# A change to a kernel

A Trainium2 kernel in raw Bass. Each change is traced through the code before it is run; then its result is given, and at the end why.

## The inputs

The reference program's inputs, by name, type and shape:

~~~text
x: float32 [4, 256, 128]
ctx_1024: float32 [4, 512, 128]
mask_Bx1xSxS2_ik1: int32 [4, 1, 256, 512]
mask_BxS2_bf1: bool [4, 512]
mask_Bx1xSxS2_bf0: bool [4, 1, 256, 512]
L0_attn_Wq: float32 [128, 128]
L0_attn_Wk: float32 [128, 128]
L0_attn_Wv: float32 [128, 128]
L0_attn_Wo: float32 [128, 128]
L0_attn_lambda_q1: float32 [8]
L0_attn_lambda_k1: float32 [8]
L0_attn_lambda_q2: float32 [8]
L0_attn_lambda_k2: float32 [8]
L0_xattn_W_fc: float32 [128, 128]
L0_xattn_b_fc: float32 [128]
L0_ffn_w_router: float32 [8, 128]
L0_ffn_W1: float32 [8, 512, 128]
L0_ffn_b1: float32 [8, 512]
L0_ffn_W2: float32 [8, 128, 512]
L0_ffn_b2: float32 [8, 128]
L0_ffn_Ws1: float32 [512, 128]
L0_ffn_bs1: float32 [512]
L0_ffn_Ws2: float32 [128, 512]
L0_ffn_bs2: float32 [128]
L1_attn_W_qkv: float32 [128, 384]
L1_attn_b_qkv: float32 [384]
L1_attn_W_out: float32 [128, 128]
L1_attn_b_out: float32 [128]
L1_attn_w_sur: float32 [128]
L1_attn_b_sur: float32 []
L1_attn_threshold: float32 []
L1_xattn_Wq: float32 [128, 128]
L1_xattn_bq: float32 [128]
L1_xattn_Wk: float32 [128, 128]
L1_xattn_bk: float32 [128]
L1_xattn_Wv: float32 [128, 128]
L1_xattn_bv: float32 [128]
L1_xattn_Wo: float32 [128, 128]
L1_xattn_bo: float32 [128]
L1_ffn_Wr: float32 [128, 8]
L1_ffn_Wg: float32 [8, 128, 256]
L1_ffn_Wu: float32 [8, 128, 256]
L1_ffn_Wd: float32 [8, 256, 128]
L1_ffn_Sg: float32 [128, 256]
L1_ffn_Su: float32 [128, 256]
L1_ffn_Sd: float32 [256, 128]
L2_attn_in_proj_weight: float32 [384, 128]
L2_attn_in_proj_bias: float32 [384]
L2_attn_gamma: float32 [1, 1, 384]
L2_attn_linear_alpha: float32 [1, 1, 128]
L2_attn_linear_gamma: float32 [1, 1, 128]
L2_attn_out_proj_weight: float32 [128, 128]
L2_attn_out_proj_bias: float32 [128]
L2_xattn_w_concat: float32 [128, 128]
L2_ffn_w_gate: float32 [352, 128]
L2_ffn_w_up: float32 [352, 128]
L2_ffn_w_down: float32 [128, 352]
L3_attn_queries: float32 [128, 128]
L3_xattn_wq_w: float32 [128, 128]
L3_xattn_wq_b: float32 [128]
L3_xattn_wk_w: float32 [128, 128]
L3_xattn_wk_b: float32 [128]
L3_xattn_wv_w: float32 [128, 128]
L3_xattn_wv_b: float32 [128]
L3_xattn_wo_w: float32 [128, 128]
L3_xattn_wo_b: float32 [128]
L3_xattn_ln_g: float32 [128]
L3_xattn_ln_b: float32 [128]
L3_ffn_router_w: float32 [8, 128]
L3_ffn_w1: float32 [8, 512, 128]
L3_ffn_b1: float32 [8, 512]
L3_ffn_w2: float32 [8, 128, 512]
L3_ffn_b2: float32 [8, 128]
~~~

## The kernel

This version passes the check below. Parts that the changes do not touch are left out, as marked.

~~~python
from contextlib import ExitStack
import numpy as np
import concourse.bass as bass
from concourse import mybir
ALU = mybir.AluOpType
ACT = mybir.ActivationFunctionType
AX = mybir.AxisListType.X
F32 = mybir.dt.float32
BF16 = mybir.dt.bfloat16
I32 = mybir.dt.int32
U8 = mybir.dt.uint8
P = 128
B, S, S2, E = 4, 256, 512, 128
H, D = 16, 8
TPB = S // P
NT = B * TPB
NC = B * S2 // P
TOK = B * S
CTX = B * S2
PAIRS = H // 2
SLOT = 64
COLS = 32
# ... lines 23 to 25 left out
BLOCKS = len(QUERY_PARTS)
ROW_MASK = BLOCKS * D
ROW_MAX = ROW_MASK + 1
K_SCORE = ROW_MASK + 1
K_EXP = ROW_MAX + 3
TWO_ONES = float(np.array([0x3F803F80], np.uint32).view(np.float32)[0])
BIG = float(2 ** 66)
# ... lines 33 to 61 left out
KEEP_AT, KEEP_N = columns([
# ... lines 63 to 72 left out
ROW_AT, ROW_N = columns([
# ... lines 74 to 78 left out
FFN_N = 9 * FH + 9 * FJ * E
A0, X0, A1, X1, X2 = "L0a", "L0x", "L1a", "L1x", "L2x"
ORDER = ["L0a", "L0x", "L0f", "L1a", "L1x", "L1f", "L2a", "L2x"]
LEAD = {A0: 12, X0: 20, X1: 20, X2: 20}
PERIOD = {A0: 8, X0: 16, X1: 16, X2: 16}
STEPS = {A0: 32, X0: 64, X1: 64, X2: 64}
STEP0 = {A0: 0, X0: 32, X1: 96, X2: 160}
BATCH0 = {A0: 0, X0: 4, X1: 8, X2: 12}
GROUP0 = {A0: 0, X0: 16, A1: 32, X1: 48, X2: 64}
SUM0 = {A0: 0, X0: 16, X1: 80, X2: 144}
USE = {A0: 0, X0: 1, A1: 2, X1: 3, X2: 4}
OVERLAP = 36
def head_slot(h):
    return h % 2 * SLOT, h // 2
# ... lines 93 to 97 left out
tail = sorted((close_slot(X2, b) + at, b, st) for st, at in CHAIN for b in range(B))
tail = [(st, b) for _, b, st in tail]
L2_ORDER = [("L2a", 0), ("L2a", 1), ("L2x", 0), ("L2x", 1), ("L2a", 2), ("L2x", 2), ("L2a", 3), ("L2x", 3)]
front = [(st, b) for st in ORDER[:6] for b in range(B)] + L2_ORDER
VAR_AT = order_of(front + tail)
NORM_AT = order_of(front + [p for p in tail if p[0] != "L3x-inner"])
TURNS = [("L2f", 7), ("L3a", 20), ("L3x", 27), ("L3f", 36)]
turned_tail = sorted((close_slot(X2, b) + at, b, st) for st, at in TURNS for b in range(B))
TURN_AT = order_of(front + [(st, b) for _, b, st in turned_tail])
BEFORE = {"L2f": "L2x", "L3a": "L2f", "L3x": "L3a", "L3f": "L3x"}
X_AT = order_of([(st, b) for st in ("L0a", "L0x", "L1a", "L1x", "L2a") for b in range(B)]
                + [(BEFORE[st], b) for st, b in tail if st in BEFORE])
BIAS_AT = order_of([(st, b) for st in ("L0x", "L1a", "L1x", "L2a") for b in range(B)])
CLOSE_AT = order_of([(st, b) for st in ("L0a", "L0x", "L1a", "L1x", "L2a", "L2x") for b in range(B)])
PROJ_AT = order_of([("L1x", b) for b in range(B)] + [("L3x", b) for b in range(B)])
# ... lines 113 to 119 stand in the diff
F2_N = 2 * F2J * P + F2
F2_AT = 27 * 2 * P
N2 = TPB * F2
F2_HID0 = 108
F2_UP0 = 144
CTX_AT = {0: [("keys", 0), ("keys", 1)], 1: [("keys", 2), ("keys", 3)], 2: [("values", 0), ("values", 1)], 7: []}
CTX_AT.update({3 + b: [("kv", 2 * b), ("kv", 2 * b + 1)] for b in range(B)})
CTX_AT[5] += [("values", 2), ("values", 3)]
CTX_STEPS = [step for u in range(2 * B) for step in CTX_AT[u]]
CTX_STEP = {step: n for n, step in enumerate(CTX_STEPS)}
CTX_BIAS = order_of([step for step in CTX_STEPS if step[0] != "keys"])
EARLY_X1 = 16
EARLY_X2 = 5
TAIL1 = 86
L1F_UNITS = 2 * (NE + 1)
# ... lines 135 to 151 left out
def build(nc, d, out, ctx):
    def sb(name, shape, dt=F32):
        return ctx.enter_context(nc.sbuf_tensor(name, shape, dt))
    def semaphore(name):
        return ctx.enter_context(nc.semaphore(name))
    pe, dve, act, pool, sp = nc.tensor, nc.vector, nc.scalar, nc.gpsimd, nc.sync
    x = sb("x", [P, NT, E])
    xn = sb("xn", [P, NT, E])
    xnT = sb("xnT", [P, TOK])
    qT = sb("qT", [P, TOK])
    q_stack = sb("q_stack", [P, B, PAIRS, S], BF16)
    self_stack = sb("self_stack", [P, PAIRS, TOK], BF16)
    ctx_stack = sb("ctx_stack", [P, PAIRS, CTX], BF16)
    parts = sb("parts", [P, 3, TOK], BF16)
    ffn_w = sb("ffn_w", [P, FFN_N])
    keep = sb("keep", [P, KEEP_N])
    rows = sb("rows", [P, ROW_N])
# ... lines 169 to 174 left out
    stats = sb("stats", [P, NT, 6])
    mv = sb("mv", [P, NT, 2])
    rstd = sb("rstd", [P, NT])
    mx = sb("mx", [P, B, 2, PAIRS, TPB])
    mparts = sb("mparts", [P, 2, 3, TPB * PAIRS], BF16)
    mT = sb("mT", [96, B, P], BF16)
    rsum = sb("rsum", [P, 2, TPB, GROUP])
    gates = sb("gates", [P, NT, NE + 1])
# ... lines 183 to 192 left out
    spike = sb("spike", [P, NT])
    cm = sb("cm", [P, NT])
    def kp(name, lo=0, n=None):
        a, w = KEEP_AT[name]
        return keep[:, a + lo:a + lo + (w - lo if n is None else n)]
    def rw(name):
        a, w = ROW_AT[name]
        return rows[:, a:a + w]
    def l0w(name):
        a, w = L0A_AT[name]
        return ffn_w[:, a:a + w]
    def wk(lo, n):
        return work[:, lo:lo + n]
# ... lines 206 to 218 left out
    outT = wk(11776, 2 * S).rearrange("p (g t) -> p g t", g=2)
    key_parts = [wk(at, 384).bitcast(BF16).rearrange("p (s t) -> p s t", s=3) for at in (11392, 7000)]
    kT = xn[:].rearrange("p t f -> p (t f)")
    rope_tmp = wk(7400, S)
    rope_sq = wk(7656, TPB * E)
    l0a_tmp = wk(7912, 2 * TPB * GROUP * DV0).rearrange("p (g c) -> p g c", g=2)
    VA0_N = NT * H0 * (DV0 + 1)
    va0 = ffn_w[:, L0A_N:L0A_N + VA0_N + COLS]
    va0_tiles = va0[:, 0:VA0_N].rearrange("p (t h e) -> p t h e", t=NT, h=H0)
    ROOM_AT = L0A_N + VA0_N + COLS
    c_parts = ffn_w[:, ROOM_AT:ROOM_AT + 3072].bitcast(BF16).rearrange("p (s t) -> p s t", s=3)
    ctxT2 = ffn_w[:, 2048:4096]
    kx = ffn_w[:, 4096:6144]
    kx_parts = ffn_w[:, 6144:9216].bitcast(BF16).rearrange("p (s t) -> p s t", s=3)
    vx_buf = ffn_w[:, 0:8 * VA].rearrange("p (g c) -> p g c", g=2)
# ... lines 234 to 240 stand in the diff
    self_flat = self_stack[:].rearrange("p h t -> p (h t)").bitcast(I32)
    mask3 = self_flat[:, 0:NT * S2 // 4].rearrange("p (t k) -> p t k", t=NT)
    l1_parts = mparts[:].rearrange("p a s c -> p (a s c)")[:, 0:48].rearrange("p (s c) -> p s c", s=3)
    l1_mT = mT[0:48, 0:2, :]
    pts = {A0: [wk(8192 + i * 1024, 1024).rearrange("p (a k q) -> p a k q", a=2, k=2) for i in range(3)],
           X0: [wk(4096 + i * 1024, 1024).rearrange("p (a k q) -> p a k q", a=2, k=2) for i in range(7)]}
    pts[X1] = pts[X2] = pts[X0]
    gatesT = parts[:].rearrange("p s t -> p (s t)").bitcast(F32)[0:NE + 1, 0:TOK]
    ps_s = [ctx.enter_context(nc.psum_tensor(f"ps_s{i}", [P, 2, 512], F32)) for i in range(2)]
    ps_e = [ctx.enter_context(nc.psum_tensor(f"ps_e{i}", [P, 512], F32)) for i in range(2)]
    ps_v = ctx.enter_context(nc.psum_tensor("ps_v", [P, 512], F32))
    ps_m = ctx.enter_context(nc.psum_tensor("ps_m", [P, 512], F32))
    bank = {"e0": ps_e[0][:], "e1": ps_e[1][:], "v": ps_v[:], "m": ps_m[:],
            "h0": ps_s[0][:, 0, :], "h1": ps_s[0][:, 1, :]}
    q_scr = nc.dram_tensor("q_scr", (B, BLOCKS, E, S), BF16)
    k_scr = nc.dram_tensor("k_scr", (B, BLOCKS, E, S), BF16)
    c_scr = nc.dram_tensor("c_scr", (BLOCKS, E, CTX), BF16)
# ... lines 258 to 260 left out
    (d_x, d_ident, d_keep, d_l0a, d_ctx, d_bf, d_rows, d_mk, d_b2, d_ones, d_mrow, d_raw,
     d_cwrite, d_kxwrite, d_lam, d_cfill, d_vload, d_mask3, d_w, d_w1, d_w2, d_w3, d_out) = (
        semaphore("dma_" + n) for n in (
            "x", "ident", "keep", "l0a", "ctx", "bf", "rows", "mk", "b2", "ones", "mrow", "raw",
            "cwrite", "kxwrite", "lam", "cfill", "vload", "mask3", "w", "w1", "w2", "w3", "out"))
    d_vx = [semaphore(f"dma_vx{i}") for i in range(2)]
    d_qwrite, d_kwrite, d_qfill, d_kfill, d_maxrow = ([semaphore(f"dma_{n}{b}") for b in range(B)]
                                                      for n in ("qwrite", "kwrite", "qfill", "kfill", "maxrow"))
    v_step, a_step, g_step = semaphore("dve_step"), semaphore("act_step"), semaphore("pool_step")
    norm_var, norm_root, norm_out, norm_turned, norm_T, bias_added = (
        semaphore("norm_" + n) for n in ("var", "root", "out", "turned", "T", "bias"))
    proj_ps, proj_T, map_T, q_split, k_split = (
        semaphore(n) for n in ("proj_ps", "proj_T", "map_T", "q_split", "k_split"))
    score_ps, maxed, exp_ps, exped, summed, lifted, turned, weighed = (
        semaphore(n) for n in ("score_ps", "maxed", "exp_ps", "exped", "summed", "lifted", "turned", "weighed"))
    max_split, max_ps, max_T = semaphore("max_split"), semaphore("max_ps"), semaphore("max_T")
    closed, close_ps, close_T, out_ps, x_done = (
        semaphore(n) for n in ("closed", "close_ps", "close_T", "out_ps", "x_done"))
    rms_var, rms_root, rope_ps, roped, v0_ps, v0_done, lam_sum, lam_exp, consts = (
        semaphore(n) for n in ("rms_var", "rms_root", "rope_ps", "roped", "v0_ps", "v0_done", "lam_sum",
                               "lam_exp", "consts"))
    rope_k, mask_row, vx_set = semaphore("rope_k"), semaphore("mask_row"), semaphore("vx_set")
    ctx_ps, ctx_done, gram_ps, gram_done, ctx_bias, c_split, kx_split, far_done, farT_ps, farT_done = (
        semaphore(n) for n in ("ctx_ps", "ctx_done", "gram_ps", "gram_done", "ctx_bias", "c_split", "kx_split",
                               "far_done", "farT_ps", "farT_done"))
    route_ps, route_in, route_exp, gated, gate_ps, gate_T, bias_ps, bias_x = (
        semaphore(n) for n in ("route_ps", "route_in", "route_exp", "gated", "gate_ps", "gate_T", "bias_ps",
                               "bias_x"))
    up_ps, silu_done, hidden, down_ps, down_x, up3_ps, hidden3 = (
        semaphore(n) for n in ("up_ps", "silu_done", "hidden", "down_ps", "down_x", "up3_ps", "hidden3"))
    qkv_ps, qkv_done = semaphore("qkv_ps"), semaphore("qkv_done")
    near_ps, near_min, root_ps, clamped, squared, rooted, rooted_s, added, added_s, logged, far_log, least_sq = (
        semaphore("l1_" + n) for n in ("near_ps", "near_min", "root_ps", "clamped", "squared", "rooted",
                                       "rooted_s", "added", "added_s", "logged", "far_log", "least_sq"))
    shift_ps, shifted, weight, l1_split, l1_mps, l1_max, map_half, sum1, map_in, map_sum, map_root, mapped, map_T_ps, spike_e, v1_done = (
        semaphore("l1_" + n) for n in ("shift_ps", "shifted", "weight", "split", "mps", "max", "map_half", "sum1", "map_in", "map_sum", "map_root",
# ... lines 297 to 299 left out
    l3_ps, l3_gram, l3_mix, l3_kv, l3_kvT, x_inner = (
        semaphore("l3_" + n) for n in ("ps", "gram", "mix", "kv", "kvT", "inner"))
# ... lines 302 to 306 left out
    def w1_of(st, e, j):
        if st == "L0f":
            return ffn_w[:, (e * FJ + j) * P:(e * FJ + j + 1) * P]
        if e < L3F_OWN:
            return ffn_w[:, (e * FJ + j) * P:(e * FJ + j + 1) * P]
        return ctx_flat[:, ((e - L3F_OWN) * FJ + j) * P:((e - L3F_OWN) * FJ + j + 1) * P]
    def w2_of(st, e, j):
        at = (e * FJ + j) * E
        if st == "L0f":
            return ffn_w[:, 9 * FH + at:9 * FH + at + E]
        if e < L3F_OWN:
            return ffn_w[:, L3F_OWN * FH + at:L3F_OWN * FH + at + E]
        at = ((NE - L3F_OWN) * FJ + (e - L3F_OWN) * FJ + j) * E
        return ctx_flat[:, at:at + E]
# ... lines 321 to 331 left out
        before = {"L0x": "L0a", "L0f": "L0x", "L1x": "L1a", "L1f": "L1x", "L2x": "L2a", "L2f": "L2x",
                  "L3a": "L2f", "L3x": "L3a", "L3f": "L3x"}[st]
# ... lines 334 to 336 left out
    def hid_unit(st, u):
        if st == "L1f":
            return wk(u % 3 * F1J * 512, F1J * 512).rearrange("p (j t) -> p j t", j=F1J)
        return wk((4096 if st == "L3f" else 0) + u % 3 * FJ * 512, FJ * 512).rearrange("p (j t) -> p j t", j=FJ)
    l1_rows = ctx_flat[:, 2048:3072].rearrange("p (t c) -> p t c", t=4)
    l1_sq = ctx_flat[:, 4096:5120]
    l1_c0 = ctx_flat[:, 5120:5120 + UH * WIDE].rearrange("p (h c) -> p h c", h=UH)
    l1_qkv = [part.rearrange("p (t c) -> p t c", t=4) for part in (ctx_flat[:, 0:4 * QKV_N], wk(9216, 4 * QKV_N))]
    rows_bank = ["v", "m", "e0", "e1"]
    l1_c = [wk(i * UH * WIDE, UH * WIDE).rearrange("p (h c) -> p h c", h=UH) for i in range(2)]
    l1_s = wk(2 * UH * WIDE, UH * WIDE).rearrange("p (h c) -> p h c", h=UH)
    l2_qkv = self_stack[:].rearrange("p h t -> p (h t)").bitcast(F32)[:, 1024:1024 + NT * 3 * E] \
        .rearrange("p (t c) -> p t c", t=NT)
    f2_raw = ffn_w[:, F2_AT:F2_AT + F2_N]
    gT, uT, dT = (ffn_w[:, F2_AT + F2_N + i * F2J * P:F2_AT + F2_N + (i + 1) * F2J * P] for i in range(3))
    f4 = {"x": (0, S), "h": (0, N2), "w": (4096, F2_N)}
    hbuf = wk(2112, N2)
    hT = [wk(2912 + i * F2J * P, F2J * P) for i in range(TPB)]
    l3_gram_buf = wk(3680, E)
    l3_mix_buf = wk(3808, E)
    def f4_work(kind):
# ... lines 358 to 360 left out
        return [wk(at + i * n, n) for i in range(2)] + [wk(sc_at, nb), wk(sc_at + nb, nb)]
# ... lines 362 to 364 left out
    def route_tmp(i):
        flat = parts[:].rearrange("p s t -> p (s t)").bitcast(F32)
        return flat[:, TOK + i * NT * NE:TOK + (i + 1) * NT * NE].rearrange("p (t e) -> p t e", e=NE)
    l1_aux = [ctx_flat[:, 3072 + i * 128:3200 + i * 128] for i in range(8)]
# ... lines 369 to 371 left out
    def l2_scores(s):
        return wk(L2_SCORE[s], (s + 1) * TPB * H)
# ... lines 374 to 376 left out
        if use in (A0, "L2a"):
# ... lines 378 to 380 left out
    def tensor_program():
# ... lines 382 to 403 left out
        def turn_max(use, b, tile):
            n = BATCH0[use] + b + 1
# ... lines 406 to 409 left out
            free[f"s{i}"] = (max_T, n)
# ... lines 411 to 432 left out
        def exps_of(use, h, parity, half):
            b, pair, unit = (h // 8, h % 8, 0) if use == A0 else (h // 16, h // 2 % 8, h % 2)
            nk, stack = (S, self_stack) if use == A0 else (S2, ctx_stack)
            p0, k = parity * SLOT, 2 * unit + half
            name = f"e{parity}"
            if half == 0:
                claim(name)
                if use == X0:
                    pe.matmul(bank[name], ident_b[:], far_k[:, b, k:k + 2, :].rearrange("p k q -> p (k q)"),
                              start=True, stop=False, skip_group_check=True)
            m = pe.matmul(bank[name][:, half * S:(half + 1) * S],
                          stack[p0:p0 + K_EXP, pair, b * nk + k * P:b * nk + (k + 1) * P],
                          q_stack[p0:p0 + K_EXP, b, pair, :], start=use != X0, stop=True,
                          skip_group_check=use == X0)
            if half == 1:
                n = 2 * (STEP0[use] + h) + parity + 1
                m.then_inc(exp_ps, 1)
                free[name] = (exped, n)
        def scores_of(use, h, parity, i):
            p0 = parity * SLOT
            if use == A0:
                b, pair = divmod(h, 8)
                for q in range(TPB):
                    m = pe.matmul(ps_s[i][:, parity, q * S:(q + 1) * S],
                                  q_stack[p0:p0 + K_SCORE, b, pair, q * P:(q + 1) * P],
                                  self_stack[p0:p0 + K_SCORE, pair, cols(b)], start=True, stop=True)
                return m
            b, pair, part = h // 16, h // 2 % 8, h % 2
            return pe.matmul(ps_s[i][:, parity, :], q_stack[p0:p0 + K_SCORE, b, pair, part * P:(part + 1) * P],
                             ctx_stack[p0:p0 + K_SCORE, pair, b * S2:(b + 1) * S2], start=True, stop=True)
        def pair_step(use, t, tile):
            h = t - LEAD[use]
            exps, scores = 0 <= h < STEPS[use], t < STEPS[use]
            if exps and h % PERIOD[use] == 0:
                pe.wait_ge(d_maxrow[h // PERIOD[use]], 32 * (BATCH0[use] // 4 + 1))
# ... lines 468 to 509 left out
        def context_step(kind, g):
# ... lines 511 to 514 left out
            if kind == "keys":
# ... lines 516 to 535 left out
        def turn_mask(b):
            claim("m")
            if b == 0:
                pe.wait_ge(far_done, NT)
            ps = ps_m[:].bitcast(BF16)
            for k in range(S2 // P):
                for q in range(TPB):
                    m = pe.transpose(ps[:, (k * TPB + q) * P:(k * TPB + q + 1) * P],
                                     far_q[:, b * TPB + q, k * P:(k + 1) * P], ident_b[:])
# ... lines 545 to 552 left out
        def l0a_slot(t):
# ... lines 554 to 561 left out
                sums(A0, g, 0, 2 * g + 1, TPB, l0a_values)
                sums(A0, g, 1, 2 * g + 1, TPB, l0a_values).then_inc(summed, 1)
                free["v"] = (lifted, GROUP0[A0] + g + 1)
            g, odd = divmod(t - 15, 2)
            if not odd and 0 <= g < 16:
                turn_group(A0, g, ring)
            for b in range(B):
                at = t - close_slot(A0, b)
                if at == 3:
                    turn_close(A0, b)
                if at == 4:
                    project_out(A0, b, l0w("oT"), ring)
                if at == 7:
                    turn_norm("L0x", b)
            if t == 10:
# ... lines 577 to 583 stand in the diff
            if t == LEAD[use] + 4:
                pe.wait_ge(d_vload, 16 * {X0: 1, X1: 2, X2: 3}[use])
            if t < STEPS[use] + LEAD[use]:
                pair_step(use, t, tile)
            if t % 16 == 1 and t > 1 and t < 80:
                turn_max(use, (t - 17) // 16, tile)
            g, k = divmod(t - LEAD[use] - 4, 4)
            if 0 <= g < 16:
                m = sums(use, g, k, 4 * g + 2 + k // 2, 4, cross_values)
                m.then_inc(summed, 1)
                free["v"] = (lifted, GROUP0[use] + g + 1)
            g, rest = divmod(t - LEAD[use] - 8, 4)
            if rest == 0 and 0 <= g < 16:
                turn_group(use, g, tile)
            for b in range(B):
# ... lines 599 to 709 left out
        def swiglu_up(u, j):
# ... lines 711 to 716 left out
            for part, name in enumerate(SWIGLU_BANKS[j]):
                claim(name)
                at = ((part * 9 + e) * F1J + j) * P
                pe.matmul(bank[name], ffn_w[:, at:at + P], xnT[:, g * 512:(g + 1) * 512],
                          start=True, stop=True).then_inc(up_ps, 1)
                free[name] = (silu_done, n + 1) if part == 0 else (hidden, HID0["L1f"] + n + 1)
        def swiglu_down(u):
# ... lines 724 to 728 left out
            for i in range(4):
                for j in range(F1J):
                    at = (18 * F1J + e * F1J + j) * P
                    m = pe.matmul(ps_e[0][:, i * P:(i + 1) * P], hid[:, j, i * P:(i + 1) * P], ffn_w[:, at:at + P],
# ... lines 733 to 815 left out
        def l1_near(u, j, tile):
# ... lines 817 to 821 left out
            for c0, n, q in ((0, P, 0), (P, S, 1)):
                for a in range(2):
                    p0 = a * SLOT
                    pe.matmul(ps_s[i][:, a, c0:c0 + n], q_stack[p0:p0 + ROW_MASK, b, pair, q * P:(q + 1) * P],
                              self_stack[p0:p0 + ROW_MASK, pair, b * S:b * S + n], start=True, stop=False,
# ... lines 827 to 833 left out
        def l1_roots(u, j, tile):
            b, half = divmod(u, 2)
            i, pair = tile(), half * 4 + j
            for k in range(TPB):
                for a in range(2):
                    p0 = a * SLOT
                    m = pe.matmul(ps_s[i][:, a, k * S:WIDE if k else S],
                                  self_stack[p0:p0 + ROW_MASK, pair, b * S + k * P:b * S + (k + 1) * P],
                                  q_stack[p0:p0 + ROW_MASK, b, pair, k * P:S], start=True, stop=True)
# ... lines 843 to 863 left out
        def l1_shift(u):
            pe.wait_ge(l1_max, u + 1)
            for j in range(4):
                i = ring()
                for a in range(2):
                    for q, cols_ in ((0, (0,)), (1, (P, S))):
                        at = (a * 4 + j) * TPB + q
                        for c0 in cols_:
                            pe.matmul(ps_s[i][:, a, c0:c0 + P], pick_b[0:48, at:at + 1].broadcast_to([48, P]),
# ... lines 873 to 903 left out
        def l1_turn_rows(b):
# ... lines 905 to 907 left out
            for part in range(2):
                for i in range(TPB):
                    m = pe.transpose(bank[name][:, part * S + i * P:part * S + (i + 1) * P],
                                     l1_rows[:, b % 2 * TPB + i, part * E:(part + 1) * E], ident)
# ... lines 912 to 1056 left out
        pe.wait_ge(d_ones, 96)
        for t in range(OVERLAP + LAST[X0]):
            if t < LAST[A0]:
                l0a_slot(t)
            if t == OVERLAP:
                pe.wait_ge(d_keep, 16)
            if t >= OVERLAP:
                cross_slot(X0, t - OVERLAP, kp("L0x_fcT"), "L0f")
# ... lines 1065 to 1080 left out
    def scalar_program():
# ... lines 1082 to 1096 left out
            act.wait_ge(close_ps, CLOSE_AT[use, b])
            act.activation(qT[:, cols(b)], ps_m[:, 0:S], ACT.Copy).then_inc(close_T, 1)
        def exps(use, h):
            pt = pts[use][h % len(pts[use])]
            for parity in range(2):
                act.wait_ge(exp_ps, 2 * (STEP0[use] + h) + parity + 1)
                if parity == 0:
                    pt_free(use, h)
                act.activation(pt[:, parity, :, :].rearrange("p k q -> p (k q)"), bank[f"e{parity}"],
                               ACT.Exp).then_inc(exped, 1)
        def pt_free(use, h):
            before = h - len(pts[use])
            if before < 0:
                return
            if use == A0:
# ... lines 1112 to 1117 stand in the diff
                act.wait_ge(consts, 1)
            act.activation(va0_tiles[:, b * TPB:(b + 1) * TPB, :, 0:DV0],
                           ps_v[:, 0:S].rearrange("p (q h e) -> p q h e", q=TPB, h=H0), ACT.Copy).then_inc(v0_done, 1)
        def context_step(kind, g):
            n = CTX_STEP[kind, g]
            ps = ps_e[n % 2][:]
            act.wait_ge(ctx_ps, n + 1)
            if kind == "keys":
                m = act.activation(kx[:, g * 512:(g + 1) * 512], ps, ACT.Identity, bias=kp("L1x_bk"))
            elif kind == "values":
                if g == 0:
                    act.wait_ge(vx_set, 1)
                if g >= 2:
                    act.wait_ge(d_vx[g % 2], 16)
                m = act.activation(vx_buf[:, g % 2, :].rearrange("p (g e) -> p g e", e=D + 1)[:, :, 0:D],
                                   ps.rearrange("p (g e) -> p g e", e=D), ACT.Copy)
            else:
                if g % 2 == 0 and g > 0:
                    act.wait_ge(gram_ps, g // 2)
                m = act.activation(kv[:, g % 2 * 2:g % 2 * 2 + 2, :].rearrange("p t c -> p (t c)"), ps, ACT.Copy)
            m.then_inc(ctx_done, 1)
        def l0a_slot(t):
            g, odd = divmod(t - 15, 2)
            if not odd and 0 <= g < 16:
                lift(A0, g, SUM0[A0] + g + 1)
            for b in range(B):
                at = t - close_slot(A0, b)
                if at == 4:
# ... lines 1146 to 1151 stand in the diff
            if 0 <= t - 12 < 32:
                exps(A0, t - 12)
            if t == 10:
                l0a_values_of(3)
        def cross_slot(use, t, following):
            g, rest = divmod(t - LEAD[use] - 8, 4)
            if rest == 0 and 0 <= g < 16:
                lift(use, g, SUM0[use] + 4 * g + 4)
            for b in range(B):
                at = t - close_slot(use, b)
                if at == 3:
# ... lines 1163 to 1168 stand in the diff
            act.wait_ge(farT_ps, b + 1)
            if b == 0:
                act.wait_ge(c_split, 4)
            act.activation(far_k[:, b, :, :].rearrange("p k q -> p (k q)"), ps_m[:].bitcast(BF16),
                           ACT.Copy).then_inc(farT_done, 1)
        def route(st, g=0, ts=slice(0, NT)):
            p_ = route_tmp(0)[:, ts]
            act.wait_ge(route_in, ROUTE_AT[st] + g)
            act.activation(p_, p_, ACT.Exp).then_inc(route_exp, 1)
        def gelu(st, u, j):
            n_exp = EXPERTS[st]
            e = u % n_exp
            n = FJ * u + j
            if u >= 3 and j == 0:
                g0, e0 = divmod(u - 3, n_exp)
# ... lines 1184 to 1294 left out
        def turned_rows(b):
            act.wait_ge(map_T_ps, b + 1)
            for part, dst in enumerate((qT, kT)):
                act.activation(dst[:, cols(b)], bank[rows_bank[b]][:, part * S:(part + 1) * S], ACT.Copy).then_inc(map_T, 1)
# ... lines 1299 to 1398 left out
        act.dma_start(keep[:, 0:P], d["keep"][:, 0:P]).then_inc(d_ident, 16)
        act.dma_start(ffn_w[:, 0:L0A_N], d["l0a"][:, :]).then_inc(d_l0a, 16)
# ... lines 1401 to 1407 left out
        for t in range(OVERLAP + LAST[X0]):
            if t < LAST[A0]:
                l0a_slot(t)
            if t >= OVERLAP:
                cross_slot(X0, t - OVERLAP, "L0f")
            if t - OVERLAP in (2, 6, 10, 14):
                turn_mask((t - OVERLAP) // 4)
        act.wait_ge(d_keep, 16)
# ... lines 1416 to 1427 left out
    def vector_program():
# ... lines 1429 to 1451 left out
        def scaled(src, st, b):
            dve.wait_ge(norm_root, VAR_AT[st, b])
            for t in tiles(b):
                dst, value = xn[:, t, :], src[:, t, :]
                if st in (X0, X2):
# ... lines 1457 to 1480 left out
        def greatest(use, t, tile):
# ... lines 1482 to 1488 left out
            else:
                b, pair, part = t // 16, t // 2 % 8, t % 2
                if use == X0:
                    for parity in range(2):
                        m = dve.tensor_tensor_reduce(ps_s[i][:, parity, :], ps_s[i][:, parity, :],
                                                     far_q[:, b * TPB + part, :], 1.0, -3e38, ALU.add, ALU.max,
                                                     mx[:, b, parity, pair, part:part + 1])
                else:
                    m = dve.tensor_reduce(mx[:, b, :, pair, part], ps_s[i][:], AX, ALU.max, negate=True)
# ... lines 1498 to 1500 left out
        def split_max(use, b, n):
            col = mx[:, b, :, :, :].rearrange("p a h q -> p a (h q)")
            dve.wait_ge(maxed, n)
            if use == X0:
# ... lines 1505 to 1509 left out
        def turned_max(use, b, tile):
            i = tile()
            if BATCH0[use]:
                dve.wait_ge(d_maxrow[b], 32 * (BATCH0[use] // 4))
            dve.wait_ge(max_ps, BATCH0[use] + b + 1)
            dve.tensor_copy(mT[:, b, :], ps_s[i][0:96, 0, 0:64].bitcast(BF16)).then_inc(max_T, 1)
# ... lines 1516 to 1520 left out
        def normalise(b, g, ps, scale):
# ... lines 1522 to 1525 left out
            if scale is not None:
                for q in range(TPB):
                    t = b * TPB + q
                    m = dve.scalar_tensor_tensor(o[:, q], heads[:, q, :, 0:D], scale[:, t:t + 1],
                                                 rs[:, q].unsqueeze(2).broadcast_to([P, GROUP, D]), ALU.mult, ALU.mult)
                return m
            return dve.tensor_tensor(o, heads[:, :, :, 0:D], rs.unsqueeze(3).broadcast_to([P, TPB, GROUP, D]), ALU.mult)
        def l0a_weigh(gg):
# ... lines 1534 to 1542 left out
            dve.tensor_tensor(tmp, heads[:, :, :, 0:DV0], rs.unsqueeze(3).broadcast_to([P, TPB, GROUP, DV0]),
# ... lines 1544 to 1556 left out
        def l0a_close(b):
# ... lines 1558 to 1560 left out
            dve.tensor_tensor(heads, heads, l0a_ss[:].unsqueeze(2).broadcast_to([P, TPB * H0, DV0]),
                              ALU.mult).then_inc(closed, 1)
        def add_out(use, b, ps, post=None):
# ... lines 1564 to 1566 left out
            if post is not None:
                settle(dve.tensor_tensor(by_tile(ps), by_tile(ps), post.unsqueeze(1).broadcast_to([P, TPB, E]), ALU.mult))
# ... lines 1569 to 1593 left out
        def lambdas():
            dve.wait_ge(d_lam, 16)
# ... lines 1596 to 1606 left out
        def cross_slot(use, t, following, tile=ring):
            if t == 0 and use == X0:
                dve.wait_ge(far_done, NT)
# ... lines 1610 to 1626 left out
        def wide(a):
            return a.unsqueeze(2).broadcast_to([P, a.shape[1], NE])
        def route_first(st, g=0, ts=slice(0, NT), ps=bank["e0"]):
            lg = ps[:, 0:NT * NE].rearrange("p (t e) -> p t e", e=NE)[:, ts]
# ... lines 1631 to 1634 left out
        def route_rest(st, eps, g=0, ts=slice(0, NT)):
            sm, r = route_views(ts)
            p_, eq, o1, o2, c = sm[0:5]
            rev = kp("rev").unsqueeze(1).broadcast_to([P, p_.shape[1], NE])
# ... lines 1639 to 1642 left out
            for o, top in ((o1, r[2]), (o2, r[3])):
                settle(dve.tensor_reduce(top, p_, AX, ALU.max))
                settle(dve.tensor_tensor(eq, p_, wide(top), ALU.is_equal))
                settle(dve.tensor_tensor(eq, eq, rev, ALU.mult))
                settle(dve.tensor_reduce(r[4], eq, AX, ALU.max))
                settle(dve.tensor_tensor(o, rev, wide(r[4]), ALU.is_equal))
# ... lines 1649 to 1821 left out
        def f4_steps(src, kind, steps, done):
# ... lines 1823 to 1825 left out
            def wide(t):
                return t.unsqueeze(2).broadcast_to([P, f4[kind][1] // FP4_BLOCK, FP4_BLOCK])
            for i in steps:
# ... lines 1829 to 1836 left out
                elif i == 4:
                    settle(dve.tensor_scalar(big.bitcast(I32), v.bitcast(I32), EXPONENT_BITS, None, ALU.bitwise_and))
# ... lines 1839 to 1879 left out
        def map_rows(b):
# ... lines 1881 to 1886 left out
            for i in range(lo, lo + TPB):
                for part in range(2):
                    m = dve.tensor_tensor(rows_by_head(l1_rows[:, i, part * E:(part + 1) * E]),
                                          by_head(u[:, i, part * E:(part + 1) * E]),
                                          factor[:, i, part, :, :].unsqueeze(3).broadcast_to([P, PAIRS, 2, D]), ALU.mult)
            settle(m)
            for part in range(2):
                first = l1_rows[:, lo:lo + TPB, part * E:(part + 1) * E] \
                    .rearrange("p t (two d h) -> p t two d h", two=2, d=D)[:, :, :, 0, :]
                m = dve.tensor_copy(first, times[:, part, lo:lo + TPB])
# ... lines 1897 to 1903 left out
        def l1_take(b, i):
            dve.wait_ge(qkv_ps, b + 1)
            dve.tensor_tensor(l1_qkv[b // 2][:, b % 2 * TPB:(b % 2 + 1) * TPB, :], ps_s[i][:, :, 0:QKV_N],
                              rw("L1a_bqkv").unsqueeze(1).broadcast_to([P, TPB, QKV_N]), ALU.add).then_inc(qkv_done, 1)
# ... lines 1908 to 2022 left out
        def l2_take(b, i):
            dve.wait_ge(qkv_ps, B + b + 1)
            dve.tensor_tensor(l2_qkv[:, b * TPB:(b + 1) * TPB, :], ps_s[i][:, :, 0:3 * E],
                              rw("L2a_bin").unsqueeze(1).broadcast_to([P, TPB, 3 * E]), ALU.add).then_inc(qkv_done, 1)
        def l2_views(s):
            n = s + 1
            sc = l2_scores(s)
            prod, o, top = wk(L2_PROD[s], n * TPB * E), wk(L2_OUT[s], TPB * E), wk(L2_SCORE[s] + n * TPB * H, TPB * H)
            return n, prod, sc, o, top
        def l2_weights(s):
            n, prod, sc, o, top = l2_views(s)
            q = l2_qkv[:, s * TPB:(s + 1) * TPB, 0:E].unsqueeze(1).broadcast_to([P, n, TPB, E])
# ... lines 2035 to 2040 left out
            dve.tensor_tensor(scn, scn, top.unsqueeze(1).broadcast_to([P, n, TPB * H]),
                              ALU.subtract).then_inc(l2_top, 1)
        def l2_values(s):
# ... lines 2044 to 2047 left out
            settle(dve.tensor_tensor(
                prod.rearrange("p (t h e) -> p t h e", h=H, e=D), v,
                sc.rearrange("p (t h) -> p t h", h=H).unsqueeze(3).broadcast_to([P, n * TPB, H, D]), ALU.mult))
        def l2_close(s):
# ... lines 2052 to 2055 left out
            settle(dve.tensor_tensor(og, og, top.unsqueeze(2).broadcast_to([P, TPB * H, D]), ALU.mult))
            dve.tensor_tensor(xn[:, s * TPB:(s + 1) * TPB, :], by_tile(o),
                              rw("L2a_alpha").unsqueeze(1).broadcast_to([P, TPB, E]), ALU.mult).then_inc(closed, 1)
# ... lines 2059 to 2079 left out
        def chain(slot):
            tile = ring if slot < TAIL0 else window_tile
            for b, at in chain_steps(slot):
# ... lines 2083 to 2138 left out
                if at == 34:
                    settle(scaled(xn, "L3x-inner", b))
                    xs = xn[:, ts, :]
                    settle(dve.tensor_tensor(xs, xs, rw("L3x_g").unsqueeze(1).broadcast_to([P, TPB, E]), ALU.mult))
                    settle(dve.tensor_tensor(xs, xs, rw("L3x_b").unsqueeze(1).broadcast_to([P, TPB, E]), ALU.add))
# ... lines 2144 to 2158 left out
        for t in range(OVERLAP + LAST[X0]):
            if t < LAST[A0]:
                l0a_slot(t)
            if t >= OVERLAP:
                cross_slot(X0, t - OVERLAP, "L0f")
        dve.wait_ge(d_keep, 16)
        dve.tensor_scalar(bq_scaled[:], kp("L1x_bq"), RSQRT8, None, ALU.mult)
        dve.wait_ge(d_mk, 16)
        dve.tensor_scalar(maskrow[:], masku8[:], -1.0, BIG, ALU.add, ALU.mult).then_inc(mask_row, 1)
# ... lines 2168 to 2178 left out
    def gpsimd_program():
# ... lines 2180 to 2184 left out
        def power(dst, done):
            pool.tensor_tensor(dst, dst, halves[:, 0:1].broadcast_to(list(dst.shape)), ALU.pow).then_inc(done, 1)
# ... lines 2187 to 2214 left out
        def split_context_keys(g):
            lo = g * 512
            pool.wait_ge(ctx_done, CTX_STEP["keys", g] + 1)
# ... lines 2218 to 2232 left out
        def l1_split_max(u):
            b, half = divmod(u, 2)
            col = mx[:, b, :, half * 4:half * 4 + 4, :]
            part = [l1_parts[:, i, :].rearrange("p (a h q) -> p a h q", a=2, q=TPB) for i in range(3)]
# ... lines 2237 to 2239 left out
            settle(pool.tensor_copy(part[0], col))
            settle(pool.tensor_tensor(col, col, part[0], ALU.subtract))
            settle(pool.tensor_copy(part[1], col))
            pool.tensor_tensor(part[2], col, part[1], ALU.subtract).then_inc(l1_split, 1)
        def context_bias(kind, g):
            pool.wait_ge(ctx_done, CTX_STEP[kind, g] + 1)
            if kind == "kv":
                part = kv[:, g % 2 * 2:g % 2 * 2 + 2, :]
                row = rw("L3x_bkv").unsqueeze(1).broadcast_to([P, 2, S])
            else:
                part = vx_buf[:, g % 2, :].rearrange("p (t h e) -> p t h e", t=4, h=H)[:, :, :, 0:D]
                row = rw("L1x_bv").rearrange("p (h e) -> p h e", e=D).unsqueeze(1).broadcast_to([P, 4, H, D])
            pool.tensor_tensor(part, part, row, ALU.add).then_inc(ctx_bias, 1)
        def l1_attention():
# ... lines 2254 to 2269 left out
            for u in range(2 * B):
# ... lines 2271 to 2280 left out
                if u > 0:
                    for kind, g in CTX_AT[u - 1]:
                        if kind == "keys":
# ... lines 2284 to 2290 left out
                    split_queries(X1, (u - 3) // 2, proj_T, PROJ_AT[X1, (u - 3) // 2])
            for kind, g in CTX_AT[2 * B - 1]:
                context_bias(kind, g)
            root(X1, B - 1)
            add_bias(X1, B - 1, rw("L1x_bo"))
            split_queries(X1, B - 1, proj_T, PROJ_AT[X1, B - 1])
        pool.memset(halves[:, 0:1], -0.5)
        pool.memset(halves[:, 1:2], 0.5)
        settle(pool.memset(vaug_pad[:, NC * VA:], 1.0))
        for b in range(B):
            root(A0, b)
        for b in range(3):
            split_keys(A0, b, rope_k, b + 1)
        split_context(0)
        split_context(1)
# ... lines 2306 to 2314 stand in the diff
            power(l0a_ss[:], rms_root)
            root("L0x", b)
            add_bias("L0x", b, rw("L0x_b"))
            split_queries(X0, b, norm_T, TURN_AT["L0x", b])
        pool.wait_ge(d_keep, 16)
        pool.tensor_tensor(rw("L2a_bout"), rw("L2a_bout"), rw("L2a_lgamma"), ALU.mult)
        pool.tensor_tensor(kp("L2a_inT"), kp("L2a_inT"), rw("L2a_gamma"), ALU.mult)
        settle(pool.tensor_tensor(rw("L2a_bin"), rw("L2a_bin"), rw("L2a_gamma"), ALU.mult))
        for b in range(B):
            root("L0f", b)
        l1_attention()
        for b in range(B):
            root("L1f", b)
        for st, b in L2_ORDER:
            root(st, b)
# ... lines 2330 to 2335 left out
    def sync_program():
        def write_parts(scr, places, src, lo, n, done):
            for part in range(3):
                at = [block for block in range(BLOCKS) if places[block] == part]
                step = at[1] - at[0] if len(at) > 1 else 1
                sp.dma_start(scr[at[0]:at[-1] + 1:step, :, lo:lo + n].rearrange("k p t -> p k t"),
                             src[:, part, :].unsqueeze(1).broadcast_to([P, len(at), n])).then_inc(done, 16)
        def fill_rows(scr, stack, done):
            for parity in range(2):
                p0 = parity * SLOT
                sp.dma_start(stack[p0:p0 + ROW_MASK, :, :],
                             scr.rearrange("k (two d h) t -> two k d (h t)", two=2, d=D)[parity]).then_inc(done, 16)
        def fill_queries(use, b):
            sp.wait_ge(d_qwrite[b], 48 * (USE[use] + 1))
            if use in (X0, A1, X2):
                before = {X0: A0, A1: X0, X2: X1}[use]
                sp.wait_ge(exp_ps, 2 * (STEP0[before] + PERIOD[before] * (b + 1)))
            if use == X1:
                sp.wait_ge(root_ps, 8 * (b + 1))
            fill_rows(q_scr[b], q_stack[:, b, :, :], d_qfill[b])
        def fill_row(stack, row, n_rows, at, done):
            n = stack.shape[-1]
            for parity in range(2):
                p0 = parity * SLOT + at
                sp.dma_start(stack[p0:p0 + n_rows, :, :], row[0:1, 0:n].unsqueeze(1)
                             .broadcast_to([n_rows, stack.shape[1], n])).then_inc(done, 16)
        def queries(use, b):
            sp.wait_ge(q_split, B * USE[use] + b + 1)
            write_parts(q_scr[b], QUERY_PARTS, parts[:, :, cols(b)], 0, S, d_qwrite[b])
        def keys(use, b):
            n = (0 if use == A0 else B) + b + 1
            sp.wait_ge(k_split, n)
            write_parts(k_scr[b], KEY_PARTS, kparts_of(use, b), 0, S, d_kwrite[b])
        def fill_self_keys(use, b):
            sp.wait_ge(d_kwrite[b], 48 if use == A0 else 96)
            fill_rows(k_scr[b], self_stack[:, :, cols(b)], d_kfill[b])
        def self_attention_inputs(use, b):
            queries(use, b)
            keys(use, b)
            fill_queries(use, b)
            fill_self_keys(use, b)
        def max_rows(use, b):
            sp.wait_ge(max_T, BATCH0[use] + b + 1)
            for parity in range(2):
                p0 = parity * SLOT + ROW_MAX
                sp.dma_start(q_stack[p0:p0 + 3, b, :, :].rearrange("s h (q t) -> s (h q) t", q=TPB),
                             mT[parity * 48:(parity + 1) * 48, b, :]).then_inc(d_maxrow[b], 16)
        def cross_inputs(use, b):
            queries(use, b)
            fill_queries(use, b)
        def fill_context(scr, row):
            fill_rows(scr, ctx_stack[:], d_cfill)
            fill_row(ctx_stack, row, 1, ROW_MASK, d_cfill)
        zero_row, one_row = d["rows01"][0:1, :], d["rows01"][1:2, :]
        mask_keys_row = m_scr.rearrange("t p -> (t p)").unsqueeze(0)
        sp.dma_start(x[:], d["x"].rearrange("b (j p) f -> p (b j) f", p=P)).then_inc(d_x, 16)
# ... lines 2392 to 2430 stand in the diff
            self_attention_inputs(A1, b)
        sp.wait_ge(down_ps, down_at("L0f", NE, B - 1))
        sp.dma_start(ctxT2, d["ctxT"][:, :]).then_inc(d_ctx, 16)
        for b in (2, 3):
            self_attention_inputs(A1, b)
        for g in range(4):
            sp.wait_ge(kx_split, g + 1)
            write_parts(kx_scr, KEY_PARTS, kx_parts[:, :, g * 512:(g + 1) * 512], g * 512, 512, d_kxwrite)
        sp.wait_ge(d_kxwrite, 192)
        sp.wait_ge(d_mrow, 16)
        sp.wait_ge(exp_ps, 2 * (STEP0[X0] + STEPS[X0]))
        sp.wait_ge(map_T, 2 * B)
        sp.wait_ge(sum1, 2)
        fill_row(ctx_stack, one_row, 3, ROW_MAX, d_cfill)
        fill_context(kx_scr, mask_keys_row)
        for g in range(4):
            sp.wait_ge(ctx_bias, CTX_BIAS["values", g])
            sp.dma_start(v_scr[:, g * 4 * VA:(g + 1) * 4 * VA], vx_buf[:, g % 2, :]).then_inc(d_vx[g % 2], 16)
            if g == 1:
                cross_inputs(X1, 0)
        cross_inputs(X1, 1)
        cross_inputs(X1, 2)
# ... lines 2453 to 2457 left out
        max_rows(X1, 0)
        cross_inputs(X1, B - 1)
        sp.dma_start(ffn_w[:, 0:F2_AT], d["L1f_w"][:, :]).then_inc(d_w1, 16)
        sp.dma_start(f2_raw, d["L2f_w"][:, :]).then_inc(d_w2, 16)
        sp.dma_start(mask3, d["mask_L3"].rearrange("b o (j p) k -> p (b o j) k", p=P)).then_inc(d_mask3, 16)
        for b in range(1, B):
            max_rows(X1, b)
        sp.wait_ge(exp_ps, 2 * (STEP0[X1] + STEPS[X1]))
        fill_context(c_scr, zero_row)
# ... lines 2467 to 2469 left out
        cross_inputs(X2, 0)
        cross_inputs(X2, 1)
        max_rows(X2, 0)
        cross_inputs(X2, 2)
        max_rows(X2, 1)
        cross_inputs(X2, 3)
        sp.wait_ge(down_ps, down_at("L1f", NE, B - 1))
        sp.dma_start(ffn_w[:, 0:own], d["L3f_w"][:, 0:own]).then_inc(d_w3, 16)
        max_rows(X2, 2)
        max_rows(X2, 3)
        sp.wait_ge(exp_ps, 2 * (STEP0[X2] + STEPS[X2]))
        sp.dma_start(ctx_flat[:, 0:2 * NE * FH - own], d["L3f_w"][:, own:]).then_inc(d_w, 16)
# ... lines 2482 to 2491 left out
def shape_constants():
# ... lines 2493 to 2495 left out
    far = np.where(k[None, :] > k[:, None], np.float32(BIG), np.float32(0))
    rev = np.broadcast_to(np.arange(NE, 0, -1, dtype=np.float32), (P, NE))
# ... lines 2498 to 2509 left out
def lay_out(inp):
# ... lines 2511 to 2523 left out
    keep = fill(KEEP_AT, KEEP_N, {
# ... lines 2525 to 2553 left out
    rows = np.zeros((1, ROW_N), np.float32)
    for name, a in r.items():
        lo, w = ROW_AT[name]
        rows[0, lo:lo + w] = a
# ... lines 2558 to 2573 left out
    arrays = {
        "const_bf16": np.stack([ident, far, pick]).astype(mybir.dt.np(BF16)),
        "rows01": np.stack([np.zeros(2048, np.float32), np.ones(2048, np.float32)]).astype(mybir.dt.np(BF16)),
        "x": g("x"), "ctxT": g("ctx_1024").reshape(CTX, E).T[by_row], "v_aug": v_aug, "keep": keep, "l0a": l0a, "rows": rows,
        "mask_L0": g("mask_Bx1xSxS2_ik1"), "mask_keys": g("mask_BxS2_bf1").view(np.uint8),
# ... lines 2579 to 2584 left out
        "L3f_w": np.concatenate([part for lo, hi in ((0, L3F_OWN), (L3F_OWN, NE))
                                 for part in (up(g("L3_ffn_w1")[lo:hi]), dn(g("L3_ffn_w2")[lo:hi]))], 1),
# ... lines 2587 to 2599 left out
~~~

## The check

Each version is built for the chip and then run in the instruction-level simulator with its race detector on. The run must end, and the outputs must be finite and agree with the reference within bounds. A version can fail by a data race, a semaphore race, a deadlock, NaN or inf, wrong values, a read of memory that it has not written, or a refusal by the build. The simulator fills memory that was never written with NaN and refuses most reads of bytes that still belong to an earlier tile. The race detector takes semaphore waits and drains, with what follows from them, as order. Queue order serves between TensorE's matmuls and transposes, except in the row-tile case below; on another engine it does not order a compute instruction's write after an earlier compute instruction's read, whatever the distance. It also counts as data races, when nothing orders them, two engines on one PSUM bank and 32-partition quadrant, reads included; two matmuls from different row tiles of one tiling mode into one bank and quadrant; and two Pool instructions in which different Q7 cores both read or both write the same 16 partitions, the cores being counted from each operand's start partition. A wait on an engine's compute instruction covers its earlier compute instructions. Most reads of SBUF or PSUM bytes last written under another tensor's name are refused, padding included.

## Change 1, to the kernel above

~~~diff
--- before.py
+++ after.py
@@ -113,7 +113,7 @@
 CHAIN_PS = [17, 20, 22, 24, 33]
 PS_AT = order_of([(at, b) for _, b, at in sorted((close_slot(X2, b) + at, b, at) for at in CHAIN_PS for b in range(B))])
 LAST = {A0: 54, X0: 96, X1: 96, X2: 93, "chain": 125}
-CFILL = {X0: 64, X1: 160, X2: 224}
+CFILL = {X0: 96, X1: 192, X2: 256}
 QKV_N = 3 * E + 1
 WIDE = S + P
 UH = 8
@@ -234,7 +234,8 @@
     kv = vaug_pad[:, 1200:1200 + 8 * E].rearrange("p (t c) -> p t c", t=4)
     ctxT = wk(2048, 2048)
     ctx_flat = ctx_stack[:].rearrange("p h t -> p (h t)").bitcast(F32)
-    mask_raw = ctx_flat[:, 0:4096].bitcast(I32).rearrange("p (t k) -> p t k", t=NT)
+    mask_raw = [part.bitcast(I32).rearrange("p (t k) -> p t k", t=NT // 2)
+                for part in (ffn_w[:, ROOM_AT + 3072:ROOM_AT + 5120], wk(4096, 2048))]
     far_q = wk(0, 2048).bitcast(BF16).rearrange("p (t k) -> p t k", t=NT)
     far_k = wk(2048, 2048).bitcast(BF16).rearrange("p (b k q) -> p b k q", b=B, k=S2 // P)
     va1 = vaug_pad[:, 0:NT * VA].rearrange("p (t h e) -> p t h e", t=NT, h=H)
@@ -577,7 +578,7 @@
                 l0a_project(3)
         def cross_slot(use, t, w_out, following, tile=ring):
             if t == 0:
-                pe.wait_ge(d_ones, 128)
+                pe.wait_ge(d_ones, 96)
                 pe.wait_ge(d_cfill, CFILL[use])
             if t == LEAD[use] and use == X0:
                 pe.wait_ge(farT_done, B)
@@ -1112,6 +1113,12 @@
                 act.wait_ge(summed, SUM0[use] + before // 2 + 1)
             else:
                 act.wait_ge(summed, SUM0[use] + 4 * (before // 4) + 2 * (before % 2) + 2)
+        def max_rows(use, b):
+            act.wait_ge(max_T, BATCH0[use] + b + 1)
+            for parity in range(2):
+                p0 = parity * SLOT + ROW_MAX
+                act.dma_start(q_stack[p0:p0 + 3, b, :, :].rearrange("s h (q t) -> s (h q) t", q=TPB),
+                              mT[parity * 48:(parity + 1) * 48, b, :]).then_inc(d_maxrow[b], 16)
         def l0a_values_of(b):
             act.wait_ge(v0_ps, b + 1)
             if b == 0:
@@ -1146,6 +1153,8 @@
                     turned_close(A0, b)
                 if at == 8:
                     turned_norm("L0x", b, qT, scale=RSQRT128)
+            if t in (11, 19, 27, 35):
+                max_rows(A0, (t - 11) // 8)
             if t == 8:
                 act.wait_ge(lam_sum, 1)
                 act.activation(lam[:, 2:4], lam[:, 0:2], ACT.Exp).then_inc(lam_exp, 1)
@@ -1163,6 +1172,8 @@
                     turned_close(use, b)
                 if at == 7 and following:
                     turned_norm(following, b, xnT)
+            if use == X0 and t in (18, 34, 50, 66):
+                max_rows(X0, (t - 18) // 16)
             if 0 <= t - LEAD[use] < STEPS[use]:
                 exps(use, t - LEAD[use])
         def turn_mask(b):
@@ -2306,9 +2317,9 @@
         split_keys(A0, 3, rope_k, 4)
         split_context(2)
         split_context(3)
-        pool.wait_ge(d_raw, 16)
+        pool.wait_ge(d_raw, 32)
         for t in range(NT):
-            pool.tensor_scalar(far_q[:, t, :], mask_raw[:, t, :], 0, -BIG, ALU.is_equal, ALU.mult).then_inc(far_done, 1)
+            pool.tensor_scalar(far_q[:, t, :], mask_raw[t // 4][:, t % 4, :], 0, -BIG, ALU.is_equal, ALU.mult).then_inc(far_done, 1)
         pool.wait_ge(d_rows, 16)
         for b in range(B):
             pool.wait_ge(rms_var, b + 1)
@@ -2392,39 +2403,37 @@
         fill_row(self_stack, one_row, 3, ROW_MAX, d_ones)
         fill_row(q_stack[:].rearrange("p b h t -> p (b h) t"), one_row, 1, ROW_MASK, d_ones)
         fill_row(self_stack, zero_row, 1, ROW_MASK, d_ones)
+        fill_row(ctx_stack, one_row, 3, ROW_MAX, d_cfill)
         lam_at = ROW_AT["lq1"][0]
         self_attention_inputs(A0, 0)
+        sp.dma_start(rows[:, lam_at:], d["rows"][0:1, lam_at:].broadcast_to([P, ROW_N - lam_at])).then_inc(d_lam, 16)
+        for b in (1, 2):
+            queries(A0, b)
+            keys(A0, b)
+        for b in (1, 2):
+            fill_queries(A0, b)
+            fill_self_keys(A0, b)
         sp.dma_start(ctxT, d["ctxT"][:, :]).then_inc(d_ctx, 16)
-        self_attention_inputs(A0, 1)
-        sp.dma_start(rows[:, lam_at:], d["rows"][0:1, lam_at:].broadcast_to([P, ROW_N - lam_at])).then_inc(d_lam, 16)
-        sp.dma_start(mask_raw, d["mask_L0"].rearrange("b o (j p) k -> p (b o j) k", p=P)).then_inc(d_raw, 16)
-        self_attention_inputs(A0, 2)
-        max_rows(A0, 0)
+        mask_tiles = d["mask_L0"].rearrange("b o (j p) k -> p (b o j) k", p=P)
+        for half in range(2):
+            sp.dma_start(mask_raw[half], mask_tiles[:, 4 * half:4 * half + 4, :]).then_inc(d_raw, 16)
         self_attention_inputs(A0, 3)
         for g in range(4):
             sp.wait_ge(c_split, g + 1)
             write_parts(c_scr, KEY_PARTS, c_parts[:, :, g * 512:(g + 1) * 512], g * 512, 512, d_cwrite)
-        max_rows(A0, 1)
         sp.dma_start(rows[:, 0:lam_at], d["rows"][0:1, 0:lam_at].broadcast_to([P, lam_at])).then_inc(d_rows, 16)
+        sp.wait_ge(d_cwrite, 192)
+        fill_context(c_scr, zero_row)
+        sp.dma_start(keep[:, P:KEEP_N], d["keep"][:, P:KEEP_N]).then_inc(d_keep, 16)
         sp.dma_start(vaug_pad[:, 0:NC * VA], d["v_aug"][:, :]).then_inc(d_vload, 16)
-        sp.dma_start(keep[:, P:KEEP_N], d["keep"][:, P:KEEP_N]).then_inc(d_keep, 16)
         sp.dma_start(masku8[:], d["mask_keys"].rearrange("b (j p) -> (b j) p", p=P)).then_inc(d_mk, 16)
         sp.dma_start(b2[:, 0, :], d["b2_L0"][:, :]).then_inc(d_b2, 16)
         sp.dma_start(b2[0:NE, 1, :], d["b2_L3"][:, :]).then_inc(d_b2, 16)
-        max_rows(A0, 2)
+        for b in range(B):
+            cross_inputs(X0, b)
         sp.wait_ge(far_done, NT)
-        sp.wait_ge(d_cwrite, 192)
-        fill_row(ctx_stack, one_row, 3, ROW_MAX, d_ones)
-        fill_context(c_scr, zero_row)
-        cross_inputs(X0, 0)
-        max_rows(A0, 3)
-        for b in range(1, B):
-            cross_inputs(X0, b)
-        max_rows(X0, 0)
         sp.wait_ge(x_done, X_AT[A0, B - 1])
         sp.dma_start(ffn_w[:, 0:FFN_N], d["L0f_w"][:, :]).then_inc(d_w, 16)
-        for b in range(1, B):
-            max_rows(X0, b)
         sp.wait_ge(mask_row, 1)
         sp.dma_start(m_scr[:, :], maskrow[:]).then_inc(d_mrow, 16)
         for b in (0, 1):
~~~

### Trace

1. The hunks, in order.
   - `CFILL` becomes 96/192/256.
   - `mask_raw` leaves `ctx_flat` for two 2048-word halves, in `ffn_w` and at `wk(4096, 2048)`.
   - PE `cross_slot` waits `d_ones` 96.
   - ACT gains `max_rows`, called in `l0a_slot` at t = 11, 19, 27, 35 and in X0's `cross_slot` at 18, 34, 50, 66.
   - Pool waits `d_raw` 32 and indexes `mask_raw[t // 4][:, t % 4, :]`.
   - SP reorders the A0 inputs, the ctx/mask/keep/v_aug loads, the ones fill of `ctx_stack` (now on `d_cfill`) and the X0 inputs, and loses `max_rows` for A0 and X0.

2. Counts on `d_cfill`. The early ones fill is two DMAs, 32. `fill_context` is `fill_rows` 32 plus `fill_row` 32, so 96 for X0. Before X1 another ones fill (32) and `fill_context` (64) give 192; before X2 a further 64 give 256. All three match. Each wait asks for the full total. The X1 fills come after `exp_ps >= 2 * (32 + 64)`, which lies after PE's wait for 96, so no later increment can help meet it.

3. Counts on `d_ones`. The printed fills are self ones, q ones and self zero: 3 × 32 = 96, the value PE already awaits before its loop. The fill that made it 128 has moved, so 96 is the new total.

4. Coverage of `ctx_stack`. `mask_raw` used to write all its partitions; now it does not. Does PE read an unwritten row? The reads are `p0:p0 + K_EXP`, which is ROW_MASK rows, one at ROW_MASK and three at ROW_MAX. `fill_rows`, the zero row and the ones row cover exactly these. They are disjoint in partitions, so their unordered DMAs do not clash. The old `far_done` wait before these fills protected the raw mask in these bytes, and the mask is gone.

5. Mask views. Each half is 2048 words = 4 × 512, int32. `mask_tiles[:, 4*half:4*half+4, :]` is [128, 4, 512]. On Pool t = 0 gives half 0 tile 0, t = 3 half 0 tile 3, t = 4 half 1 tile 0, t = 7 half 1 tile 3. Two DMAs add 32 and the wait is 32, so both have landed. The operands keep the dtypes they had.

6. Half 0 in `ffn_w`, at ROOM_AT + 3072 to + 5120. `c_parts` ends at ROOM_AT + 3072, so the two touch but do not overlap; `l0w` and `va0` lie below. Does it fit? `kx_parts` reaches word 9216, so `ffn_w` has at least that; L0A_N is left out and the sum cannot be formed. With H0·DV0 = 128, VA0_N is 1024 + 8·H0. The next writer is the `L0f_w` load, after `sp.wait_ge(far_done, NT)`, which covers Pool's eight reads. `d_cwrite` 192 covers `c_parts`, and `x_done` for batch 3 the A0 weights.

7. Half 1 at words 4096..6144 of `work`. Among the printed views are `far_q` 0..2048, `ctxT` and `far_k` 2048..4096, `key_parts` 7000 and 11392, rope scratch from 7400, A0 `pts` from 8192. None of these overlaps. `pts[X0][0]` and `[1]` do, at 4096..6144. ACT first writes there at X0 slot 20 after `exp_ps`. PE reaches those matmuls only past `pe.wait_ge(farT_done, B)`; ACT raises that after `farT_ps`, and PE's transposes follow `pe.wait_ge(far_done, NT)`. Pool's reads are thus ordered before ACT's writes. Views in lines 206 to 218 are left out.

8. ACT's `max_rows`, memory. The source `mT[:, b, :]` is written by DVE, whose completion increments `max_T`; ACT waits `BATCH0 + b + 1` (A0: 1..4, X0: 5..8). Before X0 rewrites `mT`, DVE waits `d_maxrow[b] >= 32`, so A0's two DMAs from it have landed. X1 waits 64, after both ACT pairs.

9. A lost order? On SP, X0's `max_rows` followed `fill_queries`, whose wait on `exp_ps` proved that A0's exps had finished reading the ROW_MAX rows. ACT's `max_rows` has no such wait of its own. But `max_T` 5 follows `max_ps` 5, a PE instruction in combined slot 36 + 17 = 53. A0's exps end at slot 31 + 12 = 43 in PE's order, and a wait on an engine's compute instruction covers its earlier compute instructions. For b = 3 the turn is at slot 36 + 65. The write after read is closed. The write after A0's DMA is closed by DVE's `d_maxrow` wait. SP's `fill_queries` writes only `p0:p0 + ROW_MASK`, below ROW_MAX, so it may run beside them.

10. Deadlock through ACT, A0. At slot 11 ACT waits `max_T` 1. Batch 0 scores are slots 0..7 and no A0 exp is needed before slot 12; `l0a_values_of(3)` at t = 10 is already issued. At slot 19 ACT waits `max_T` 2, having issued exps 0..6. PE's exp h = 7 at slot 19 needs the banks freed by h = 6, which is available. PE needs `d_maxrow[1]` at slot 20. Slots 27 and 35 repeat this before 28 and 36. Lifts for the slot precede `max_rows` in ACT. A0's exact `turn_max` slot is left out, but it must come before the exps needing that batch's row.

11. Deadlock, X0. PE turns at t = 17, 33, 49, 65 and needs the rows at 20, 36, 52, 68; ACT comes at 18, 34, 50, 66. At 34 ACT has issued exps up to h = 13, and PE's slot 33 exp (h = 13) needs only h = 12 freed. `turn_mask` at 2..14 is already past 18's first block. No cycle appears.

12. SP order, start. For b = 1 and 2, `queries` and `keys` come before the fills. `key_parts` has two buffers, b = 2 reusing that of b = 0, whose `d_kwrite[0]` DMAs are already issued. `ctxT` now comes after `keys(A0, 2)`, which waits `k_split` 3. Pool runs its three `split_keys` before `split_context(0)`, so it does not wait for the context first. `d_lam` is issued earlier than before, so `lambdas()` cannot hold up the chain.

13. SP order, later. `self_attention_inputs(A0, 3)` needs the projection at t = 10, before any max row. `c_split` 4 needs `ctxT`, already issued. The keep load follows `d_cwrite` 192; its printed PE user waits at OVERLAP, and Pool's `d_keep` wait follows its X0 splits. `d_rows` is issued before `cross_inputs(X0, 0)`, whose `q_split` 5 depends on it. `cross_inputs(X0, 3)` needs `q_split` 8, from A0's closes. PE up to about slot 53 needs X0 queries of b = 0 and 1 only, which SP has supplied. `fill_queries(X0, 3)` waits for A0's exp at slot 43. The far wait and the `L0f_w` load come next without a cycle.

14. Weighing. Counters, coverage, the new `mask_raw` bytes and the moved DMAs close on the printed lines. The riskiest new access is X0's max rows written by ACT without SP's `exp_ps` wait, closed by `act.wait_ge(max_T, BATCH0[use] + b + 1)` through `max_ps` on PE. Next is the mask half under `pts[X0]`, closed by PE's `farT_done` wait. What remains is the unseen size of `l0a` and the unseen `work` views. The forecast is a pass.

Verdict before the run: it passes the check (chance of passing: 82 in 100).

### Result

The version passed the check. It also gave the right result on a Trainium2 chip.

## Why change 1 passed

A near version failed with a semaphore race:

~~~text
SemaphoreRace: PE (I-98) waits for semaphore $109 dma_ones >= 96, which can be met by SP (I-13280) (incremented it to 16), SP (I-13281) (incremented it to 32), SP (I-13282) (incremented it to 48), SP (I-13283) (incremented it to 64), SP (I-13284) (incremented it to 80), SP (I-13285) (incremented it to 96) and also by SP (I-13282) (incremented it to 48), SP (I-13283) (incremented it to 64), SP (I-13284) (incremented it to 80), SP (I-13285) (incremented it to 96), SP (I-13286) (incremented it to 112), SP (I-13287) (incremented it to 128): on hardware the wait may pass after either.
~~~

From that version to this one:

~~~diff
--- before.py
+++ after.py
@@ -114,5 +114,5 @@
 PS_AT = order_of([(at, b) for _, b, at in sorted((close_slot(X2, b) + at, b, at) for at in CHAIN_PS for b in range(B))])
 LAST = {A0: 54, X0: 96, X1: 96, X2: 93, "chain": 125}
-CFILL = {X0: 64, X1: 160, X2: 224}
+CFILL = {X0: 96, X1: 192, X2: 256}
 QKV_N = 3 * E + 1
 WIDE = S + P
@@ -579,5 +579,5 @@
         def cross_slot(use, t, w_out, following, tile=ring):
             if t == 0:
-                pe.wait_ge(d_ones, 128)
+                pe.wait_ge(d_ones, 96)
                 pe.wait_ge(d_cfill, CFILL[use])
             if t == LEAD[use] and use == X0:
@@ -2404,5 +2404,5 @@
         fill_row(q_stack[:].rearrange("p b h t -> p (b h) t"), one_row, 1, ROW_MASK, d_ones)
         fill_row(self_stack, zero_row, 1, ROW_MASK, d_ones)
-        fill_row(ctx_stack, one_row, 3, ROW_MAX, d_ones)
+        fill_row(ctx_stack, one_row, 3, ROW_MAX, d_cfill)
         lam_at = ROW_AT["lq1"][0]
         self_attention_inputs(A0, 0)
~~~

The easiest place to break was the early ones fill of `ctx_stack`. It is now issued at SP's start, beside the three fills on `d_ones`, while PE has `pe.wait_ge(d_ones, 96)` before its loop. The line that keeps this right is `fill_row(ctx_stack, one_row, 3, ROW_MAX, d_cfill)`: `d_ones` then receives six DMAs, exactly 96, so the wait means that all six have landed.

The near version put those two DMAs on `d_ones`. Eight increments, 128 in all, were then in flight against a wait for 96. The message says that I-13280 to I-13285 can meet it, and so can I-13282 to I-13287, which leaves the first fill possibly not landed. The Trainium skill's DMA page gives the hardware side: DMAs sharing one semaphore can fill each other's count.

In the kernel before the change the same fill also used `d_ones`. There SP issued it after `max_rows(A0, 0)`, whose `sp.wait_ge(max_T, ...)` depends on PE work past the wait for 96.

`CFILL` follows the move: 32 + 64 = 96, then 192 and 256. Each is the full total issued so far, and the X1 and X2 additions come only after `exp_ps` waits that PE meets past its previous `d_cfill` wait. The rule comes from the message, the counts from the code.

The trace in hindsight. The forecast was right. Steps 2 and 3 decided it: `d_ones` ends at 3 × 32 = 96, the value awaited before the loop, and each `CFILL` value is a full total that no later increment can help meet. Step 3 did not spell out the surplus race that the near version shows, but its exact total closes it. Steps 6, 7 and 10 left doubts over the size of `ffn_w`, the unprinted `work` views and A0's exact turn slot; the pass settles them for the simulator, and the chip run gave the right result.

To carry over. When a DMA fill moves earlier in the program, check every wait on its semaphore that used to precede it: unless the increments that the wait does not count are ordered after it or after those that it counts, it no longer says which transfers landed, and the moved fill needs that order or another semaphore, or the wait the full total.
